# A change to a kernel

A Trainium2 kernel in raw Bass. Each change is traced through the code before it is run; then its result is given, and at the end why.

## The inputs

From the reference program:

~~~python
kernel_name = 'mk_seq_preln_d2_jaxref_r8_e67c14'
~~~

The reference program's inputs, by name, type and shape:

~~~text
L0_attn_tokens: float32 [8, 256, 128]
L0_attn_Wq: float32 [128, 256]
L0_attn_Wkv: float32 [128, 1280]
L0_attn_Wout: float32 [1024, 128]
L0_ffn_w_gate: int32 [384, 128]
L0_ffn_w_up: int32 [384, 128]
L0_ffn_w_down: int32 [128, 384]
L1_attn_W: float32 [128]
L1_attn_U: float32 [128]
L1_attn_time_mix_k: float32 [1, 1, 128]
L1_attn_time_mix_v: float32 [1, 1, 128]
L1_attn_time_mix_r: float32 [1, 1, 128]
L1_attn_Wk: float32 [128, 128]
L1_attn_Wv: float32 [128, 128]
L1_attn_Wr: float32 [128, 128]
L1_attn_Wo: float32 [128, 128]
L1_ffn_router_w: float32 [128, 8]
L1_ffn_router_b: float32 [8]
L1_ffn_w1: float32 [8, 128, 512]
L1_ffn_b1: float32 [8, 512]
L1_ffn_w2: float32 [8, 512, 128]
L1_ffn_b2: float32 [8, 128]
~~~

## The kernel

This version passes the check below. Parts that the changes do not touch are left out, as marked.

~~~python
from contextlib import ExitStack
import concourse.bass as bass
from concourse import mybir
F32 = mybir.dt.float32
BF16 = mybir.dt.bfloat16
F16 = mybir.dt.float16
I32 = mybir.dt.int32
U32 = mybir.dt.uint32
ALU = mybir.AluOpType
ACT = mybir.ActivationFunctionType
AX = mybir.AxisListType
P = 128
BATCH, T = 8, 256
# ... lines 14 to 31 left out
class Chain:
    def __init__(self, eng, sem, base=0):
        self.eng, self.sem, self.base, self.n = eng, sem, base, 0
    def done(self, ins):
# ... lines 36 to 56 left out
def attention_phase(nc, block, x_in, Wq, Wkv, Wout, ident_in, pick_in, sel_in, halves_in, x_res, sem_of, load_next, prepare_next, ahead, wkv):
    with ExitStack() as ctx:
        def sb(name, shape, dt=F32):
            return ctx.enter_context(nc.sbuf_tensor("at_" + name, shape, dt))
        def bank(name, shape=(P, 512)):
            return ctx.enter_context(nc.psum_tensor("at_" + name, list(shape), F32))
        sem = sem_of("at")
# ... lines 64 to 125 left out
        LAST = BATCH - 1
# ... lines 127 to 138 left out
        def _(pe):
            mm = nc.tensor.matmul
# ... lines 141 to 345 left out
        def _(act):
# ... lines 347 to 349 left out
            def copy_xT(b, bank):
# ... lines 351 to 353 left out
                nc.scalar.copy(xnT[b % 2][:, :], bank[:, 0:T]).then_inc(xT_ready, 1)
# ... lines 355 to 363 left out
            def keep_qk(b, s, bank):
# ... lines 365 to 372 left out
                else:
                    for p in range(2):
                        nc.scalar.activation(k[b % 2][p][:, :, :], two, ACT.Copy, scale=halves[:, p:p + 1])
                nc.scalar.activation(sq_qk[:, 2 * s:2 * s + 2, :], two, ACT.Square).then_inc(qk_ready, 1)
            def relu(Q):
                for half in range(2):
# ... lines 379 to 382 left out
                    nc.scalar.activation(attn[n % 4][:, :, :, :].rearrange("p e j t -> p e (j t)"), sim[half][:, :, :],
                                         ACT.Relu).then_inc(relu_ready, 1)
# ... lines 385 to 393 left out
            def copy_norms(n, bank):
# ... lines 395 to 397 left out
                nc.scalar.copy(squares[:, :], bank[:, 0:T]).then_inc(ns_copied, 1)
            def copy_fT(b, bank):
# ... lines 400 to 402 left out
                nc.scalar.copy(fT[:, :], bank[:, :].bitcast(BF16)[:, 0:T]).then_inc(fT_ready, 1)
# ... lines 404 to 407 left out
            def slot(b):
                nxt, far = b + 1 <= LAST, b + 2 <= LAST
# ... lines 410 to 451 left out
            for b in range(BATCH):
                if b == LAST - 1:
                    act.wait_ge(wkv.loaded, 160)
                    nc.scalar.activation(ahead.decay[:, 0:1], wkv.cols[:, 0:1], ACT.Exp).then_inc(ahead.decay_ready, 1)
# ... lines 456 to 459 left out
            copy_fT(LAST - 1, m2)
# ... lines 461 to 467 left out
            tanh(LAST)
            ahead.normalize_f(act, 2)
            ahead.silu_of(act, 1, 1, g_bank)
            copy_fT(LAST, m2)
# ... lines 472 to 478 left out
        def _(dve):
            v = nc.vector
            link = Chain(dve, dve_chain)
            def normalize_x(b):
                if b:
                    dve.wait_ge(tx_done, b)
                for t in range(TPB):
                    at = TPB * b + t
                    last = v.tensor_scalar(xn[:, t, :], xr[:, at, :], mv[:, at, 0:1], rstd[:, at:at + 1], ALU.subtract, ALU.mult)
                last.then_inc(xn_ready, 1)
            def read_norms(n, out_of, qk_of, bank):
# ... lines 490 to 494 left out
                sums_in = bank[:, T:2 * T].rearrange("p (t g c) -> p t g c", t=TPB, g=4)
# ... lines 496 to 524 left out
            def residual(b, bank):
                dve.wait_ge(out_done, b + 1)
                at = x_res[:, b * T:(b + 1) * T]
                v.tensor_tensor(at, at, bank[:, 0:T], ALU.add).then_inc(x1_ready, 1)
# ... lines 529 to 531 left out
            def slot(b):
                nxt, far, old = b + 1 <= LAST, b + 2 <= LAST, b > 1
# ... lines 534 to 543 left out
                if b == LAST:
# ... lines 545 to 555 left out
                if b == LAST:
# ... lines 557 to 562 left out
                if b == LAST - 1:
                    first_statistics(0)
            def first_statistics(c):
                dve.wait_ge(x1_ready, 2 * c + 2)
                ahead.statistics(link, ahead.of_ffn, c * TPC, c)
                link.done(ahead.averages(link, ahead.of_ffn, c * TPC, (c + 1) * TPC))
            def x_stats(first, end):
                for t in range(first, end):
# ... lines 571 to 573 left out
                    link.done(v.bn_stats(stats[:, t, :], xr[:, t, :]))
                link.wait()
                for t in range(first, end):
                    link.done(v.bn_aggr(mv[:, t, :], stats[:, t, :]))
                link.wait()
                var, r = ln_var[:, first:end], rstd[:, first:end]
                link(v.tensor_scalar(var, mv[:, first:end, 1], LN_EPS, None, ALU.add))
# ... lines 581 to 608 left out
            o, last = LAST - 1, LAST
# ... lines 610 to 623 left out
            link.done(ahead.averages(link, ahead.of_mix, 0, TPC))
# ... lines 625 to 635 left out
            link.done(ahead.averages(link, ahead.of_mix, 2 * TPC, 3 * TPC))
# ... lines 637 to 639 left out
        def _(pool):
# ... lines 641 to 658 left out
            def inverse_norms(n, out_of, qk_of):
# ... lines 660 to 665 left out
                link(g.tensor_scalar(y.bitcast(I32), x.bitcast(I32), -0.5, RSQRT_MAGIC, ALU.mult, ALU.add))
                for _ in range(3):
                    link(g.tensor_tensor(a, y, y, ALU.mult))
                    link(g.tensor_tensor(a, a, x, ALU.mult))
                    link(g.tensor_scalar(a, a, -0.5, 1.5, ALU.mult, ALU.add))
                    link(g.tensor_tensor(y, y, a, ALU.mult))
                if qk_of is not None:
# ... lines 673 to 677 left out
                    link.done(g.tensor_tensor(r4[qk_of % 3][:, :, :], r[:, :, 0, :], r[:, :, 0, :], ALU.mult))
                if out_of is not None:
# ... lines 680 to 683 left out
                    link.done(g.tensor_tensor(inv_n[:, :, :], fy, r_qk[out_of % 3][:, :, 0, :], ALU.mult))
                link.wait()
            def factors(b):
# ... lines 687 to 692 left out
                link(g.tensor_tensor(f_rest[:, :, :], f[:, :, :], part[0], ALU.subtract))
                link(g.tensor_copy(part[1], f_rest[:, :, :]))
                g.tensor_tensor(part[2], f_rest[:, :, :], part[1], ALU.subtract).then_inc(f_ready, 1)
            def slot(b):
                nxt = b + 1 <= LAST
# ... lines 698 to 704 left out
            for b in range(BATCH):
                if b == LAST - 1:
                    prepare_next(pool, nc.gpsimd)
                slot(b)
            inverse_norms(BATCH + 2, LAST, None)
            factors(LAST)
        return x1_ready
CHUNKS = 4
# ... lines 713 to 717 left out
class FfnInputs:
    def __init__(self, ctx, nc):
        self.w_int = ctx.enter_context(nc.sbuf_tensor("ff_w_int", [P, 3, HIDDEN], I32))
        self.w_gu = ctx.enter_context(nc.sbuf_tensor("ff_w_gu", [P, 2, HIDDEN], F32))
        self.w_dn = ctx.enter_context(nc.sbuf_tensor("ff_w_dn", [P, HB, P], F32))
# ... lines 723 to 730 left out
    def dequantise(self, pool, g):
        pool.wait_ge(self.loaded, 64)
        g.tensor_scalar(self.w_gu[:, :, :], self.w_int[:, 0:2, :], INT_SCALE, None, ALU.mult).then_inc(self.w_ready, 1)
# ... lines 734 to 739 stand in the diff
        def sb(name, shape):
            return ctx.enter_context(nc.sbuf_tensor("wk_" + name, shape, F32))
# ... lines 742 to 754 left out
    def prepare(self, pool, g):
        pool.wait_ge(self.loaded, 160)
        g.tensor_scalar(self.keep[:, :], self.cols[:, 2:5], -1.0, 1.0, ALU.mult, ALU.add).then_inc(self.prepared, 1)
# ... lines 758 to 765 left out
EXPERTS, EXPERT_HIDDEN, CAPACITY = 8, 512, 320
SLOTS = EXPERTS * CAPACITY
KB = EXPERT_HIDDEN // P
# ... lines 769 to 772 left out
RAISED = float(2 ** 23)
# ... lines 774 to 782 left out
class MoeInputs:
    def __init__(self, ctx, nc):
        def sb(name, shape):
            return ctx.enter_context(nc.sbuf_tensor("mo_" + name, shape, F32))
        self.ident, self.tri32 = sb("ident", [P, P]), sb("tri32", [P, P])
        self.iota, self.tokens = sb("iota", [P, EXPERTS]), sb("tokens", [P, TILES])
        self.rw, self.rb = sb("rw", [P, EXPERTS]), sb("rb", [P, EXPERTS])
# ... lines 790 to 800 left out
    def load(self, sp, a):
        for dst, src in ((self.ident[:, :], a["c_ident"]), (self.rw[:, :], a["router_w"]), (self.tri32[:, :], a["tri"]),
# ... lines 803 to 830 left out
class Ahead:
    def __init__(self, ctx, nc, ffn, x_res):
        def sb(name, shape):
            return ctx.enter_context(nc.sbuf_tensor("ah_" + name, shape, F32))
        def sem(name):
            return ctx.enter_context(nc.semaphore("ah_" + name))
# ... lines 837 to 839 left out
        self.xw, self.xwT = sb("xw", [P, TPC, P]), [sb(f"xwT{i}", [P, CW // T, T + 1]) for i in range(2)]
# ... lines 841 to 856 left out
    def transpose(self, src, xt, done):
        for a in range(TPC):
            last = self.nc.tensor.transpose(xt[:, a * P:(a + 1) * P], src(a), self.ffn.ident[:, :])
        last.then_inc(done, 1)
# ... lines 861 to 866 left out
    def gate(self, pe, c, k, bank):
        pe.wait_ge(self.xfT_ready, c + 1)
        if HB * c + k:
            pe.wait_ge(self.silu_ready, HB * c + k)
        self.nc.tensor.matmul(bank, self.ffn.w_gu[:, 0, k * P:(k + 1) * P], self.xfT[c % 2][:, :], start=True,
                              stop=True).then_inc(self.gate_done, 1)
# ... lines 873 to 878 left out
    def down(self, pe, c, bank):
# ... lines 880 to 882 left out
        for a in range(TPC):
            for k in range(HB):
                done = self.nc.tensor.matmul(bank[:, a * P:(a + 1) * P], self.h[:, k, a * P:(a + 1) * P], self.ffn.w_dn[:, k, :],
                                             start=k == 0, stop=k == HB - 1)
        done.then_inc(self.down_done, 1)
    def normalize(self, dst, c, t, at, done):
        for a in range(TPC):
            n = c * TPC + a
            last = self.nc.scalar.activation(dst(a), self.x_res[:, n * P:(n + 1) * P], ACT.Identity,
                                             bias=t["shift"][:, at + a:at + a + 1], scale=t["rstd"][:, at + a:at + a + 1])
        last.then_inc(done, 1)
# ... lines 894 to 908 left out
    def copy_w(self, act, c, xt):
# ... lines 910 to 912 left out
        self.nc.scalar.copy(self.xwT[c % 2][:, :, 1:T + 1], xt.rearrange("p (b t) -> p b t", t=T)).then_inc(self.xwT_ready, 1)
# ... lines 914 to 918 left out
    def hidden(self, dve, c, k, bank):
        dve.wait_ge(self.silu_ready, HB * c + k + 1)
        dve.wait_ge(self.up_done, HB * c + k + 1)
# ... lines 922 to 930 stand in the diff
    def statistics(self, link, t, at, c):
        for a in range(TPC):
            n = c * TPC + a
            link.done(self.nc.vector.bn_stats(t["stats"][:, at + a, :], self.x_res[:, n * P:(n + 1) * P]))
    def averages(self, link, t, first, end):
        link.wait()
        for a in range(first, end):
            last = self.nc.vector.bn_aggr(t["mv"][:, a, :], t["stats"][:, a, :])
            if a < end - 1:
                link.done(last)
        return last
    def inverse_deviations(self, link, t, first, end, done):
# ... lines 943 to 945 left out
        link(nc.vector.tensor_scalar(var, t["mv"][:, first:end, 1], LN_EPS, None, ALU.add))
        rsqrt(nc, link, rstd, var, a, rstd.bitcast(I32), var.bitcast(I32))
        self.shifts(t, first, end, done)
    def shifts(self, t, first, end, done):
        self.nc.vector.scalar_tensor_tensor(t["shift"][:, first:end], t["mv"][:, first:end, 0], -1.0, t["rstd"][:, first:end],
                                            ALU.mult, ALU.mult).then_inc(done, 1)
class RouteState:
    def __init__(self, ctx, nc):
        def sb(name, shape, dt=F32):
            return ctx.enter_context(nc.sbuf_tensor("ro_" + name, shape, dt))
# ... lines 956 to 958 left out
def mid_phase(nc, block, attended, ahead, wkv, moe, state, x_res, sem_of, load_next):
    with ExitStack() as ctx:
        def sb(name, shape, dt=F32):
            return ctx.enter_context(nc.sbuf_tensor("mi_" + name, shape, dt))
        def bank(name):
            return ctx.enter_context(nc.psum_tensor("mi_" + name, [P, 512], F32))
        sem = sem_of("mi")
        NB = CW // T
        LAST = CHUNKS - 1
        seq = [P, NB, T]
        by_batch = lambda t: t[:, :].rearrange("p (b t) -> p b t", b=NB)
        flat = lambda t: t[:, :, :].rearrange("p b t -> p (b t)")
        full = lambda t: t[:, :, :]
        w, w_old, minus, cols, minus_u = wkv.w, wkv.w_old, wkv.minus, wkv.cols, wkv.minus_u
        decay, xwT = ahead.decay, ahead.xwT
# ... lines 974 to 980 stand in the diff
        e2 = here[:, 1, :, :]
        rows, source, source_ready = state.rows, state.source, state.source_ready
        iota, tokens, rwt, rb = moe.iota, moe.tokens, moe.rw, moe.rb
# ... lines 984 to 991 left out
        prod = sb("prod", [P, 2, WIDE, EXPERTS])
        top, best = (sb(n, [P, WIDE]) for n in ("top", "best"))
        expert = sb("expert", [P, 2, WIDE])
        ln = ahead.of_mix
        seed, eps = sb("seed", [P, 10 * TPC]), sb("eps", [P, 1])
        xt, g_bank, u_bank, yf_bank, v_bank, r_bank, yw_bank, d_bank = (
            bank(n) for n in ("xt", "g", "u", "yf", "v", "r", "yw", "d"))
        ROUTED = ((0, 2 * TPC), (2 * TPC, TILES))
        FINAL = len(ROUTED) - 1
        beyond = sb("beyond", [P, SLOT_TILES])
# ... lines 1002 to 1015 left out
        consts, xm_ready, tm_done, xmT_ready = sem("consts"), sem("xm_ready"), sem("tm_done"), sem("xmT_ready")
        xf_added, xfT_ready, xwT_ready, r_done = ahead.xf_added, ahead.xfT_ready, ahead.xwT_ready, ahead.r_done
# ... lines 1018 to 1024 stand in the diff
        logits_done, shifted, exp_ready = sem("logits_done"), sem("shifted"), sem("exp_ready")
        mask_ready, counts_done, routed, meta_ready = sem("mask_ready"), sem("counts_done"), sem("routed"), sem("meta_ready")
# ... lines 1027 to 1038 left out
            return eng.tensor_scalar(at_lane[r][:, k, t, :], lanes16[:, :], lane_of[r][:, k, t:t + 1], None, ALU.is_equal)
        @block.sync
        def _(sp):
            sp.wait_ge(attended, BATCH)
            load_next(sp)
            own = moe.rows[1:1 + TOKENS, :].rearrange("(p a) d -> p a d", p=P)
            sp.wait_ge(consts, 13)
            for c in range(CHUNKS):
                tiles = slice(c * TPC, (c + 1) * TPC)
                sp.wait_ge(xm_ready, c + 1)
                sp.wait_ge(meta_ready, group_of(c) + 1)
                sp.dma_start(own[:, tiles, :], rows[:, tiles, :]).then_inc(state.rows_stored, 16)
        @block.gpsimd
        def _(pool):
            pool.wait_ge(attended, BATCH)
            g = nc.gpsimd
            g.memset(eps[:, :], LN_EPS).then_inc(consts, 1)
            g.memset(pp[:, :, 0:1], MIN_P).then_inc(consts, 1)
            g.memset(sums[:, :, :, 0:1], 0.0).then_inc(consts, 1)
            moe.make_blanks(g)
            g.memset(ones[:, :], 1.0).then_inc(consts, 1)
            g.memset(one_row[:, :], 1.0).then_inc(consts, 1)
            pool.wait_ge(moe.consts_loaded, 16 * 9)
            g.tensor_scalar(centring[:, :], moe.ident[:, :], -1.0 / P, None, ALU.add).then_inc(consts, 1)
            g.tensor_copy(tri[:, :], moe.tri32[:, :]).then_inc(consts, 1)
            g.tensor_scalar(low_iota[:, :], iota[:, :], -float(EXPERTS), None, ALU.add).then_inc(consts, 1)
            g.tensor_scalar(slot_base[:, :], iota[:, :], float(CAPACITY), RAISED - 1.0, ALU.mult, ALU.add).then_inc(consts, 1)
            g.tensor_copy(lanes16[:, :], moe.lanes[:, :]).then_inc(consts, 1)
            g.tensor_scalar(thresholds[:, :], moe.lanes[:, 0:SLOT_TILES + 1], float(P), RAISED, ALU.mult, ALU.add).then_inc(consts, 1)
            g.tensor_scalar(number[:, :], tokens[:, :], 1.0, None, ALU.add).then_inc(consts, 1)
            g.tensor_copy(rows[:, :, TOKEN], tokens[:, :]).then_inc(consts, 1)
            pool.wait_ge(consts, 13)
            def weigh_tokens(r):
                first, end = ROUTED[r]
                pool.wait_ge(above_ready, r + 1)
                shape = [P, 2, counts[r], SLOT_TILES + 1]
                g.tensor_tensor(above[r][:, :, :, :], above[r][:, :, :, :],
# ... lines 1076 to 1084 left out
        def _(pe):
            mm = nc.tensor.matmul
            def transpose_m(c):
                pe.wait_ge(xw_added, c + 1)
                if c < LAST - 1:
                    pe.wait_ge(xwT_ready, 3 if c == 0 else c + 2)
                elif c < LAST:
# ... lines 1092 to 1095 left out
            def transpose_w(c):
                if c == 2:
                    pe.wait_ge(ahead.silu_ready, HB * LAST + 2)
# ... lines 1099 to 1104 left out
            def project(m, c, dst):
                mm(by_batch(dst), w_old[m][:, :], xwT[c % 2][:, :, 0:T], start=True, stop=False)
                return mm(by_batch(dst), w[m][:, :], xwT[c % 2][:, :, 1:T + 1], start=False, stop=True)
# ... lines 1108 to 1114 left out
            def subtract_max(c):
                pe.wait_ge(pp_ready, c + 1)
                mm(by_batch(d_bank), minus[:, :], pp[:, :, 0:T], start=False, stop=True, skip_group_check=True).then_inc(d_done, 1)
            def project_v(c):
                pe.wait_ge(xwT_ready, c + 1)
                if c:
                    pe.wait_ge(v_used, c)
# ... lines 1122 to 1128 stand in the diff
                pe.wait_ge(ahead.silu_ready, HB * c + max(k - 1, 0))
                mm(bank[:, :], ahead.ffn.w_gu[:, 0, k * P:(k + 1) * P], ahead.xfT[c % 2][:, :], start=True,
                   stop=True).then_inc(ahead.gate_done, 1)
            def up(c, k, bank):
                if bank is yf_bank and formed(c - 1):
                    pe.wait_ge(xf_added, c)
                if bank is yw_bank:
                    pe.wait_ge(xw_added, c - 2)
                else:
                    pe.wait_ge(ahead.h_ready, HB * c + max(k - 1, 0))
                mm(bank[:, :], ahead.ffn.w_gu[:, 1, k * P:(k + 1) * P], ahead.xfT[c % 2][:, :], start=True,
                   stop=True).then_inc(ahead.up_done, 1)
            def output(c):
                pe.wait_ge(rw_ready, c + 1)
# ... lines 1143 to 1149 stand in the diff
                pe.wait_ge(ahead.silu_ready, HB * CHUNKS)
                mm(g_bank[:, 0:EXPERTS], centring[:, :], rwt[:, :], start=True, stop=True).then_inc(centred, 1)
                nc.tensor.transpose(g_bank[:, 2 * P:2 * P + EXPERTS * KB], moe.b1_rows[:, :],
                                    moe.ident[0:EXPERTS * KB, 0:EXPERTS * KB]).then_inc(centred, 1)
            def logit(c):
# ... lines 1155 to 1159 left out
                for a in range(TPC):
                    last = mm(route_bank(group_of(c))[:, at + a, :], xmT[:, a * P:(a + 1) * P], rwc[:, :], start=True, stop=True)
                last.then_inc(logits_done, 1)
            def count_before(r):
# ... lines 1164 to 1166 left out
                mm(place, one_row[0:1, :], slot_base[0:1, :].unsqueeze(1).to_broadcast([1, n, EXPERTS]), start=True, stop=False)
                for earlier in range(r):
                    pe.wait_ge(mask_ready, 2 * earlier + 2)
                    for k in range(2):
                        for t in range(counts[earlier]):
                            mm(place, ones[:, :], hot[earlier][:, k, t:t + 1, :].to_broadcast([P, n, EXPERTS]), start=False, stop=False)
            def count(r):
                n = counts[r]
                place = route_bank(r)
                for k in range(2):
                    pe.wait_ge(mask_ready, 2 * r + k + 1)
                    mm(place, tri[:, :], hot[r][:, k, :, :], start=False, stop=False)
                    for t in range(n - 1):
                        last = mm(place[:, t + 1:n, :], ones[:, :], hot[r][:, k, t:t + 1, :].to_broadcast([P, n - t - 1, EXPERTS]),
                                  start=False, stop=k == 1 and t == n - 2)
                last.then_inc(counts_done, 1)
            def find(r):
# ... lines 1184 to 1188 left out
                for k in range(2):
                    for t in range(counts[r]):
                        if r == FINAL:
                            pe.wait_ge(last_lanes, k * counts[r] + t + 1)
                        last = mm(yf_bank[:, 0:SLOT_TILES + 1], at_lane[r][:, k, t, :], above[r][:, k, t, :], start=r + k + t == 0,
                                  stop=r == FINAL and k == 1 and t == counts[r] - 1, skip_group_check=True)
                last.then_inc(found, 1)
            def stay_busy(n):
                for _ in range(n):
                    mm(yw_bank[:, :], moe.ident[:, :], ahead.xfT[0][:, :], start=True, stop=True)
            project_k(0)
            ahead.gate(pe, 2, 1, g_bank[:, :])
            ahead.gate(pe, 2, 2, g_bank[:, :])
# ... lines 1202 to 1211 left out
            gate(3, 0, g_bank)
# ... lines 1213 to 1215 left out
            gate(3, 1, xt)
# ... lines 1217 to 1219 left out
            up(3, 2, yw_bank)
            gate(3, 2, g_bank)
# ... lines 1222 to 1246 left out
            pe.wait_ge(totals, LAST + 1)
# ... lines 1248 to 1257 left out
        def _(act):
# ... lines 1259 to 1266 left out
            def weigh(c, half):
                act.wait_ge(d_done, c + 1)
                exps = ((full(e1b), full(e2b)), (full(e1), e2))[half]
                below, above = ((decay[:, 0:1], decay[:, 1:2]), (cols[:, 1:2], minus_u[:, :]))[half]
                if c and half:
                    act.wait_ge(totals, c)
                elif c:
                    act.wait_ge(sums_ready, 2 * c)
                for n, (scale, bias) in enumerate(((1.0, below), (-1.0, above))):
                    if c:
                        act.wait_ge(e_ready, 4 * (c - 1) + 2 * half + n + 1)
                    nc.scalar.activation(full(u[2 * half + n]), by_batch(d_bank), ACT.Relu, scale=scale, bias=bias).then_inc(u_ready, 1)
                for n, dst in enumerate(exps):
                    act.wait_ge(u_ready, 4 * c + 2 * half + n + 1)
                    nc.scalar.activation(dst, full(u[2 * half + n]), ACT.Exp, scale=-1.0).then_inc(e_ready, 1)
            def seeds(c):
                first, end = norm_columns(c)
                act.wait_ge(var_ready, c + 1)
                nc.scalar.activation(ln["var"][:, first:end], ln["mv"][:, first:end, 1], ACT.Ln, bias=eps[:, :]).then_inc(log_var, 1)
# ... lines 1286 to 1292 stand in the diff
                act.wait_ge(log_ready, c + 1)
                nc.scalar.activation(full(inv_den), full(inv_den), ACT.Exp, scale=-1.0).then_inc(inv_ready, 1)
# ... lines 1295 to 1309 stand in the diff
                nc.scalar.activation(expd(r), logits[:, 0:n, :], ACT.Exp).then_inc(exp_ready, 1)
            ahead.silu_of(act, 2, 1, g_bank[:, :])
            ahead.silu_of(act, 2, 2, g_bank[:, :])
            nc.scalar.preload_act_table_set("natural_log_exp_and_others")
            act.wait_ge(consts, 3)
            weigh(0, 0)
            ahead.copy_w(act, 1, xt[:, :])
            weigh(0, 1)
# ... lines 1318 to 1341 stand in the diff
            seeds(1)
            copy_m(1)
# ... lines 1344 to 1353 stand in the diff
            copy_m(2)
# ... lines 1355 to 1361 stand in the diff
            normalize_m(3)
        @block.vector
        def _(dve):
            v = nc.vector
            link = Chain(dve, chain)
            tt, stt = v.tensor_tensor, v.scalar_tensor_tensor
            def add_ffn(c):
                ahead.add_ffn(dve, c, yf_bank[:, :])
                dve.wait_ge(xf_added, c + 1)
# ... lines 1371 to 1377 stand in the diff
            def inverse_deviations(c):
                first, end = norm_columns(c)
                var, rstd, a, y = ln["mv"][:, first:end, 1], ln["rstd"][:, first:end], ln["a"][:, first:end], seed[:, first:end]
                dve.wait_ge(seed_ready, c + 1)
                link(stt(a, var, LN_EPS, y, ALU.add, ALU.mult))
                link(stt(a, a, -0.5, y, ALU.mult, ALU.mult))
                link(stt(rstd, a, 1.5, y, ALU.add, ALU.mult))
                ahead.shifts(ln, first, end, ahead.ln_ready)
            def running_max(c):
# ... lines 1387 to 1389 left out
                for b in range(NB):
                    done = v.tensor_tensor_scan(pp[:, b, 1:T + 1], decay[:, 1:2].to_broadcast([P, T]), by_batch(d_bank)[:, b, :],
                                                MIN_P, ALU.add, ALU.max)
                    if b < NB - 1:
                        link.done(done)
                done.then_inc(pp_ready, 1)
            def states(c, between=None):
                dve.wait_ge(e_ready, 4 * c + 2)
                dve.wait_ge(v_done, c + 1)
                link(tt(full(ev), full(e2b), by_batch(v_bank), ALU.mult))
                for n, src in enumerate((ev, e2b)):
                    for b in range(NB):
                        done = v.tensor_tensor_scan(sums[:, n, b, 1:T + 1], e1b[:, b, :], src[:, b, :], 0.0, ALU.mult, ALU.add)
                        if b < NB - 1:
                            link.done(done)
# ... lines 1405 to 1410 stand in the diff
                dve.wait_ge(sums_ready, 2 * c + 2)
                link(tt(past[:, :, :, :], sums[:, :, :, 0:T], e1[:, :, :].unsqueeze(1).to_broadcast([P, 2, NB, T]), ALU.mult))
# ... lines 1413 to 1431 stand in the diff
                r = group_of(c)
                at, to = c * TPC - ROUTED[r][0], (2 * c + 3) * TPC
                own, shape = logits[:, at:at + TPC, :], [P, TPC, EXPERTS]
                dve.wait_ge(logits_done, max(c + 1, 2))
                link(tt(own, route_bank(r)[:, at:at + TPC, :], ln["rstd"][:, to:to + TPC].unsqueeze(2).to_broadcast(shape), ALU.mult))
                link(tt(own, own, rb[:, :].unsqueeze(1).to_broadcast(shape), ALU.add))
            def shift(r):
# ... lines 1439 to 1441 left out
                tt(own, own, top[:, 0:n].unsqueeze(2).to_broadcast(shape), ALU.subtract).then_inc(shifted, 1)
                dve.wait_ge(shifted, r + 1)
            def choose(r):
# ... lines 1445 to 1449 left out
                link(stt(own(cand), own(logits), 0.0, low, ALU.is_equal, ALU.mult))
                for k in range(2):
                    if k:
                        dve.wait_ge(exp_ready, r + 1)
                        dve.wait_ge(mask_ready, 2 * r + 1)
                        link(stt(own(masked), hot[r][:, 0, :, :], -2.0, expd(r), ALU.mult, ALU.add))
                        link(v.reduce_max(best[:, 0:n], own(masked), AX.X))
                        link(tt(own(eq), own(masked), every(best), ALU.is_equal))
                        link(tt(own(cand), own(eq), low, ALU.mult))
                    link(v.tensor_reduce(expert[:, k, 0:n], own(cand), AX.X, ALU.min))
                    tt(hot[r][:, k, :, :], low, every(expert[:, k, :]), ALU.is_equal).then_inc(mask_ready, 1)
                link.done(v.tensor_scalar(limit[r][:, :, :], expert[:, :, 0:n], float(CAPACITY), RAISED + (EXPERTS + 1) * CAPACITY - 1.0,
                                          ALU.mult, ALU.add))
                tt(rows[:, first:end, LOWER], expert[:, 0, 0:n], expert[:, 1, 0:n], ALU.min).then_inc(meta_ready, 1)
            def place(r):
# ... lines 1465 to 1469 left out
                link(tt(prod[:, :, 0:n, :], hot[r][:, :, :, :], route_bank(r).unsqueeze(1).to_broadcast(both), ALU.mult))
                link(v.reduce_sum(every(raw), prod[:, :, 0:n, :], AX.X))
                link(tt(every(over), every(raw), every(limit), ALU.is_gt))
                link(stt(every(place_of), every(over), FAR, every(raw), ALU.mult, ALU.add))
                link.done(v.tensor_scalar(every(lane_of).bitcast(I32), every(place_of).bitcast(I32), RAISED_LANE, None, ALU.bitwise_and))
                tt(above[r][:, :, :, :], every(place_of).unsqueeze(3).to_broadcast(by_tile),
                   thresholds[:, :].unsqueeze(1).unsqueeze(1).to_broadcast(by_tile), ALU.is_ge).then_inc(above_ready, 1)
                link.wait()
                v.tensor_scalar(every(lane_of), every(lane_of), -RAISED, None, ALU.add).then_inc(routed, 1)
# ... lines 1479 to 1482 left out
                            lane_factor(v, r, k, t).then_inc(last_lanes, 1)
            def sources():
                dve.wait_ge(found, len(ROUTED))
                link(v.tensor_copy(beyond[:, :], yf_bank[:, 1:SLOT_TILES + 1]))
                tt(source[:, :], yf_bank[:, 0:SLOT_TILES], beyond[:, :], ALU.subtract).then_inc(source_ready, 1)
            dve.wait_ge(consts, 3)
            running_max(0)
            ahead.statistics(link, ahead.of_ffn, LAST * TPC, LAST)
            link.done(ahead.averages(link, ahead.of_ffn, LAST * TPC, TILES))
            ahead.inverse_deviations(link, ahead.of_ffn, LAST * TPC, TILES, ahead.ln_f_ready)
            states(0)
            total(0)
            ahead.hidden(dve, 2, 0, u_bank[:, :])
            gate(0)
# ... lines 1497 to 1502 left out
            states(1, lambda: inverse_deviations(0))
            total(1)
# ... lines 1505 to 1512 stand in the diff
            dve.wait_ge(consts, 13)
            states(2, lambda: inverse_deviations(1))
            weigh_logits(0)
            weigh_logits(1)
            shift(0)
            choose(0)
            place(0)
            total(2)
            gate(2)
            running_max(3)
# ... lines 1523 to 1530 stand in the diff
            inverse_deviations(3)
            weigh_logits(3)
            shift(1)
# ... lines 1534 to 1536 left out
def moe_phase(nc, block, inputs, state, a, out, x_res, sem_of):
    with ExitStack() as ctx:
        def sb(name, shape, dt=F32):
            return ctx.enter_context(nc.sbuf_tensor("mo_" + name, shape, dt))
        def bank(name):
            return ctx.enter_context(nc.psum_tensor("mo_" + name, [P, 512], F32))
        sem = sem_of("mo")
# ... lines 1544 to 1546 left out
        HALF, PAIR, RING, BANKS, AHEAD = P // 2, 5, 9, 3, 4
        LAST = EXPERTS - 1
# ... lines 1549 to 1577 left out
        def whole(e, n):
            return e % 2 == 1 and n == 0 and e < LAST
        def waits_for_other_half(e, n):
            return e % 2 == 0 and n == 2 and e < LAST - 1
        def buffer(e, n):
            t, at, r, _ = parts(e)[n]
            if e == LAST:
# ... lines 1585 to 1644 left out
        def _(pe):
            mm = nc.tensor.matmul
            def stay_busy(n):
                for _ in range(n):
                    mm(h_bank[1][:, :], ident[:, :], x_res[:, 0:512], start=True, stop=True)
# ... lines 1650 to 1656 left out
            def up(e):
                pe.wait_ge(w1_loaded[e % 2], 16 * (e // 2 + 1))
                pe.wait_ge(xeT_ready, e + 3)
                for k in range(KB):
                    pe.wait_ge(gelu_ready, KB * (e - 1) + k + 1)
                    mm(h_bank[k][:, 0:CAPACITY], w1[e % 2][:, k * P:(k + 1) * P], xeT[:, e * CAPACITY:(e + 1) * CAPACITY],
                       start=True, stop=True).then_inc(up_done, 1)
            def down(e):
                pe.wait_ge(w2_loaded[e % 2], 16 * (e // 2 + 1))
                for n, (_, at, r, slot) in enumerate(parts(e)):
# ... lines 1667 to 1669 left out
                    for k in range(KB):
                        if n == 0:
                            pe.wait_ge(gelu_ready, KB * e + k + 1)
                        done = mm(part_banks[part % BANKS][at:at + r, 0:P], hT[e % 2][:, k, slot:slot + r], w2[e % 2][:, k, :],
                                  start=k == 0, stop=k == KB - 1)
                    done.then_inc(part_done, 1)
            def first_up(n):
                own = slice(n * P, min((n + 1) * P, CAPACITY))
                pe.wait_ge(xeT_ready, n + 1)
                for k in range(KB):
                    done = mm(h_bank[k][:, own], w1[0][:, k * P:(k + 1) * P], xeT[:, own], start=True, stop=True)
                    if n == 2:
                        done.then_inc(up_done, 1)
# ... lines 1683 to 1692 left out
            for e in range(EXPERTS):
                if e:
                    up(e)
                if e < LAST:
# ... lines 1697 to 1699 left out
        def _(act):
            nc.scalar.preload_act_table_set("gelu_and_others")
            for e in range(EXPERTS):
                if e > 1:
                    act.wait_ge(part_done, 3 * (e - 1))
                for k in range(KB):
                    act.wait_ge(up_done, KB * e + k + 1)
                    nc.scalar.activation(hT[e % 2][:, k, :], h_bank[k][:, 0:CAPACITY], ACT.Gelu,
                                         bias=b1[:, KB * e + k:KB * e + k + 1]).then_inc(gelu_ready, 1)
# ... lines 1709 to 1714 left out
        def _(dve):
# ... lines 1716 to 1726 left out
            def gate_and_target(e):
# ... lines 1728 to 1734 left out
                link.done(v.reduce_sum(divisor[:, own], xe[:, own, P:P + EXPERTS], AX.X))
# ... lines 1736 to 1738 left out
                for at, cols, expert in parts_of:
                    link(v.tensor_scalar(later[at, cols], xe[at, cols, LOWER], float(expert - EXPERTS), float(TOKENS), ALU.is_lt, ALU.mult))
# ... lines 1741 to 1743 left out
                v.tensor_tensor(to[:, own], later[:, own], xe[:, own, TOKEN], ALU.add).then_inc(to_ready, 1)
            def last_half():
                t = parts(LAST)[0][0]
                dve.wait_ge(to_ready, LAST)
# ... lines 1748 to 1751 left out
            for e in range(EXPERTS):
                if e < LAST:
                    copy_slots(e + 1)
                bias = b2[:, e * P:(e + 1) * P]
                for n, (t, at, r, _) in enumerate(parts(e)):
# ... lines 1757 to 1759 left out
                    if e < LAST and t >= RING:
                        dve.wait_ge(out_sem, 16 * (t // RING))
                    v.tensor_tensor(rows, part_banks[part % BANKS][at:at + r, 0:P], bias[at:at + r, :], ALU.add).then_inc(part_read, 1)
# ... lines 1763 to 1765 left out
                if e < LAST:
                    gate_and_target(e + 1)
                if e == LAST - 1:
                    last_half()
            for k in range(2):
                for c in range(CHUNKS):
# ... lines 1772 to 1775 left out
                    v.tensor_tensor(x, x, got[:, k, c * TPC:(c + 1) * TPC, :].rearrange("p a d -> p (a d)"), ALU.add).then_inc(
# ... lines 1777 to 1798 left out
        ahead = Ahead(ctx, nc, ffn_inputs, x_res)
# ... lines 1800 to 1816 left out
def kernel(**inputs):
# ... lines 1818 to 1821 left out
    for name, a in inputs.items():
        a = np.asarray(a)
        if name.startswith(("L0_ffn_w_", "L1_attn_W")) and a.ndim == 2:
            a = a.T
# ... lines 1826 to 1833 left out
    out = nc.dram_tensor("out", [BATCH, T, P], F32, kind="ExternalOutput").ap()
    two_layer_program(nc, args, out.rearrange("b t d -> (b t) d"))
    return run_bass_kernel_spmd(nc, [{"in_" + name: a for name, a in arrays.items()}], core_ids=[0]).results[0]["out"]
~~~

## The check

Each version is built for the chip and then run in the instruction-level simulator with its race detector on. The run must end, and the outputs must be finite and agree with the reference within bounds. A version can fail by a data race, a semaphore race, a deadlock, NaN or inf, wrong values, a read of memory that it has not written, or a refusal by the build. The simulator fills memory that was never written with NaN and refuses most reads of bytes that still belong to an earlier tile.

## Change 1, to the kernel above

~~~diff
--- before.py
+++ after.py
@@ -734,6 +734,7 @@
         g.tensor_scalar(self.w_dn[:, :, :].rearrange("p k d -> p (k d)"), self.w_int[:, 2, :], INT_SCALE, None,
                         ALU.mult).then_inc(self.w_ready, 1)
 MIN_P = -1e38
+GATE_LIMIT = float(2 ** 55)
 MIX = ("k", "v", "r")
 class WkvInputs:
     def __init__(self, ctx, nc):
@@ -922,9 +923,9 @@
         if c:
             dve.wait_ge(self.down_done, c)
         self.nc.vector.tensor_tensor(self.h[:, k, :], self.silu[k][:, :], bank, ALU.mult).then_inc(self.h_ready, 1)
-    def add(self, c, y, added):
+    def add(self, c, y, added, op=ALU.add):
         x = self.x_res[:, c * CW:(c + 1) * CW]
-        self.nc.vector.tensor_tensor(x, x, y, ALU.add).then_inc(added, 1)
+        self.nc.vector.tensor_tensor(x, x, y, op).then_inc(added, 1)
     def add_ffn(self, dve, c, bank):
         dve.wait_ge(self.down_done, c + 1)
         self.add(c, bank, self.xf_added)
@@ -974,7 +975,7 @@
         pp = sb("pp", [P, NB, T + 1])
         sums = sb("sums", [P, 2, NB, T + 1])
         u = [sb(f"u{i}", seq) for i in range(4)]
-        e1b, e2b, e1, ev, inv_den, q, rw = (sb(n, seq) for n in ("e1b", "e2b", "e1", "ev", "inv_den", "q", "rw"))
+        e1b, e2b, e1, ev, inv_den, minus_rw = (sb(n, seq) for n in ("e1b", "e2b", "e1", "ev", "inv_den", "minus_rw"))
         soft = sb("soft", [P, CW])
         pair = lambda n: sb(n, [P, 2, NB, T])
         here, past, total_of, scaled = pair("here"), pair("past"), pair("total"), pair("scaled")
@@ -1018,7 +1019,7 @@
         k_done, v_done, d_done = sem("k_done"), sem("v_done"), sem("d_done")
         pp_ready, sums_ready, v_used, totals = sem("pp_ready"), sem("sums_ready"), sem("v_used"), sem("totals")
         u_ready, e_ready = sem("u_ready"), sem("e_ready")
-        gate_part, log_gate, gated = sem("gate_part"), sem("log_gate"), sem("gated")
+        gate_exp, den_ready = sem("gate_exp"), sem("den_ready")
         log_ready, inv_ready, scaled_ready, rw_ready, out_done, xw_added = (
             sem("log_ready"), sem("inv_ready"), sem("scaled_ready"), sem("rw_ready"), sem("out_done"), sem("xw_added"))
         var_ready, log_var, seed_ready = sem("var_ready"), sem("log_var"), sem("seed_ready")
@@ -1122,7 +1123,7 @@
                 project("v", c, v_bank).then_inc(v_done, 1)
             def project_r(c):
                 if c:
-                    pe.wait_ge(rw_ready, c)
+                    pe.wait_ge(gate_exp, c)
                 project("r", c, r_bank).then_inc(r_done, 1)
             def gate(c, k, bank):
                 pe.wait_ge(ahead.xfT_ready, c + 1)
@@ -1143,7 +1144,7 @@
                 if c:
                     pe.wait_ge(xw_added, c)
                 for a in range(TPC):
-                    done = mm(yw_bank[:, a * P:(a + 1) * P], flat(rw)[:, a * P:(a + 1) * P], w["o"][:, :], start=True, stop=True)
+                    done = mm(yw_bank[:, a * P:(a + 1) * P], flat(minus_rw)[:, a * P:(a + 1) * P], w["o"][:, :], start=True, stop=True)
                 done.then_inc(out_done, 1)
             def centre():
                 pe.wait_ge(consts, 13)
@@ -1286,7 +1287,7 @@
                 act.wait_ge(log_var, c + 1)
                 nc.scalar.activation(seed[:, first:end], ln["var"][:, first:end], ACT.Exp, scale=-0.5).then_inc(seed_ready, 1)
             def invert(c):
-                act.wait_ge(totals, c + 1)
+                act.wait_ge(den_ready, c + 1)
                 if c:
                     act.wait_ge(scaled_ready, c)
                 nc.scalar.activation(full(inv_den), total_of[:, 1, :, :], ACT.Ln).then_inc(log_ready, 1)
@@ -1295,15 +1296,8 @@
             def gate(c):
                 act.wait_ge(r_done, c + 1)
                 if c:
-                    act.wait_ge(log_gate, c)
-                nc.scalar.activation(soft[:, :], r_bank[:, :], ACT.Abs).then_inc(gate_part, 1)
-                act.wait_ge(gate_part, 3 * c + 1)
-                nc.scalar.activation(soft[:, :], soft[:, :], ACT.Exp, scale=-1.0).then_inc(gate_part, 1)
-                act.wait_ge(gate_part, 3 * c + 2)
-                nc.scalar.activation(soft[:, :], soft[:, :], ACT.Ln, bias=1.0).then_inc(gate_part, 1)
-            def open_gate(c):
-                act.wait_ge(log_gate, c + 1)
-                nc.scalar.activation(r_bank[:, :], r_bank[:, :], ACT.Exp).then_inc(gated, 1)
+                    act.wait_ge(den_ready, c)
+                nc.scalar.activation(soft[:, :], r_bank[:, :], ACT.Exp, scale=-1.0).then_inc(gate_exp, 1)
             def exp_logits(r):
                 n = ROUTED[r][1] - ROUTED[r][0]
                 act.wait_ge(shifted, r + 1)
@@ -1318,24 +1312,22 @@
             gate(0)
             ahead.normalize_f(act, 3)
             invert(0)
-            open_gate(0)
             ahead.copy_f(act, 3, xt[:, :])
             weigh(1, 0)
             weigh(1, 1)
             seeds(0)
+            gate(1)
             ahead.silu_of(act, 3, 0, g_bank[:, :])
             ahead.silu_of(act, 3, 1, xt[:, :])
             ahead.normalize_w(act, 2)
             ahead.silu_of(act, 3, 2, g_bank[:, :])
             ahead.copy_w(act, 2, xt[:, :])
             nc.scalar.preload_act_table_set("natural_log_exp_and_others")
-            gate(1)
             act.wait_ge(centred, 2)
             nc.scalar.copy(rwc[:, :], g_bank[:, 0:EXPERTS]).then_inc(rwc_ready, 1)
             nc.scalar.copy(moe.b1[:, :], g_bank[:, 2 * P:2 * P + EXPERTS * KB]).then_inc(rwc_ready, 1)
             copy_m(0)
             invert(1)
-            open_gate(1)
             weigh(2, 0)
             weigh(2, 1)
             normalize_m(0)
@@ -1344,10 +1336,9 @@
             ahead.normalize_w(act, 3)
             ahead.copy_w(act, 3, xt[:, :])
             exp_logits(0)
+            gate(2)
             normalize_m(1)
-            gate(2)
             invert(2)
-            open_gate(2)
             weigh(3, 0)
             weigh(3, 1)
             seeds(2)
@@ -1355,7 +1346,6 @@
             gate(3)
             normalize_m(2)
             invert(3)
-            open_gate(3)
             copy_m(3)
             seeds(3)
             exp_logits(1)
@@ -1371,7 +1361,7 @@
                 ahead.statistics(link, ln, 2 * c * TPC, c)
             def add_output(c):
                 dve.wait_ge(out_done, c + 1)
-                ahead.add(c, yw_bank[:, :], xw_added)
+                ahead.add(c, yw_bank[:, :], xw_added, ALU.subtract)
                 dve.wait_ge(xw_added, c + 1)
                 ahead.statistics(link, ln, (2 * c + 3) * TPC, c)
                 ahead.averages(link, ln, *norm_columns(c)).then_inc(var_ready, 1)
@@ -1405,6 +1395,16 @@
                     done.then_inc(sums_ready, 1)
                     if n == 0 and between:
                         between()
+            def last_total(c):
+                dve.wait_ge(e_ready, 4 * c + 4)
+                dve.wait_ge(sums_ready, 2 * c + 2)
+                link(tt(past[:, 1, :, :], sums[:, 1, :, 0:T], full(e1), ALU.mult))
+                link(tt(total_of[:, 1, :, :], past[:, 1, :, :], e2, ALU.add))
+                gate(c)
+                tt(here[:, 0, :, :], e2, by_batch(v_bank), ALU.mult).then_inc(v_used, 1)
+                link(tt(past[:, 0, :, :], sums[:, 0, :, 0:T], full(e1), ALU.mult))
+                dve.wait_ge(v_used, c + 1)
+                tt(total_of[:, 0, :, :], past[:, 0, :, :], here[:, 0, :, :], ALU.add).then_inc(totals, 1)
             def total(c):
                 dve.wait_ge(e_ready, 4 * c + 4)
                 tt(here[:, 0, :, :], e2, by_batch(v_bank), ALU.mult).then_inc(v_used, 1)
@@ -1413,19 +1413,20 @@
                 dve.wait_ge(v_used, c + 1)
                 tt(total_of[:, :, :, :], past[:, :, :, :], here[:, :, :, :], ALU.add).then_inc(totals, 1)
             def gate(c):
-                dve.wait_ge(gate_part, 3 * c + 3)
-                stt(r_bank[:, :], r_bank[:, :], 0.0, soft[:, :], ALU.min, ALU.subtract).then_inc(log_gate, 1)
+                dve.wait_ge(gate_exp, c + 1)
+                link(v.tensor_scalar(soft[:, :], soft[:, :], GATE_LIMIT, 1.0, ALU.min, ALU.add))
+                if c < LAST:
+                    dve.wait_ge(totals, c + 1)
+                tt(total_of[:, 1, :, :], total_of[:, 1, :, :], by_batch(soft), ALU.mult).then_inc(den_ready, 1)
             def finish(c):
                 dve.wait_ge(inv_ready, c + 1)
                 dve.wait_ge(totals, c + 1)
                 tt(scaled[:, :, :, :], total_of[:, :, :, :], inv_den[:, :, :].unsqueeze(1).to_broadcast([P, 2, NB, T]),
                    ALU.mult).then_inc(scaled_ready, 1)
                 dve.wait_ge(scaled_ready, c + 1)
-                link(stt(full(q), scaled[:, 1, :, :], -2.0, scaled[:, 0, :, :], ALU.add, ALU.mult))
-                dve.wait_ge(gated, c + 1)
                 if c:
                     dve.wait_ge(out_done, c)
-                stt(full(rw), full(q), -1.0, by_batch(r_bank), ALU.mult, ALU.mult).then_inc(rw_ready, 1)
+                stt(full(minus_rw), scaled[:, 1, :, :], -2.0, scaled[:, 0, :, :], ALU.add, ALU.mult).then_inc(rw_ready, 1)
             def shape_of(r):
                 return [P, ROUTED[r][1] - ROUTED[r][0], EXPERTS]
             def weigh_logits(c):
@@ -1505,8 +1506,8 @@
             ahead.hidden(dve, 3, 0, u_bank[:, :])
             ahead.hidden(dve, 3, 1, yf_bank[:, :])
             ahead.hidden(dve, 3, 2, yw_bank[:, :])
+            gate(1)
             running_max(2)
-            gate(1)
             finish(1)
             add_ffn(3)
             add_output(1)
@@ -1523,8 +1524,7 @@
             finish(2)
             add_output(2)
             states(3, lambda: inverse_deviations(2))
-            total(3)
-            gate(3)
+            last_total(3)
             finish(3)
             weigh_logits(2)
             add_output(3)
~~~

### Trace

1. Hunks in order.
 - `GATE_LIMIT` = 2^55 is added.
 - `Ahead.add` gets `op=ALU.add`.
 - Buffers `q`, `rw` become `minus_rw`, one [P, NB, T] tile fewer.
 - Semaphores `gate_part`, `log_gate`, `gated` become `gate_exp`, `den_ready`.
 - `project_r` waits on `gate_exp` instead of `rw_ready`; `output` reads `minus_rw`.
 - `invert` waits on `den_ready`.
 - ACT `gate` is one Exp from `r_bank` to `soft`; `open_gate` and its four calls go.
 - ACT `gate(1)` moves before `silu_of(3, 0)`, `gate(2)` before `normalize_m(1)`.
 - `add_output` subtracts. `last_total` is new.
 - DVE `gate` multiplies `total_of[:, 1]` by `soft`; `finish` loses a multiply.
 - DVE `gate(1)` moves before `running_max(2)`; `total(3)`, `gate(3)` become `last_total(3)`.

2. Is the algebra kept? Formerly rw = -(s1-2)·s0·sigmoid(r), with s = total/den. Now den' = total1·(1+exp(-r)), s0 = total0·inv and s1 = den'·inv, near 1. `minus_rw` = (s1-2)·s0 = -total0/den'. That is minus the old gated value, with the same one-step correction of `inv_den`. `tensor_tensor(x, x, y, op)` with subtract gives x - y, so the sign returns. `add_ffn` calls `self.add(c, bank, self.xf_added)`, so it keeps the addition.

3. Can a range break? `soft` passes through min 2^55, then +1. An overflowing Exp would be clamped before any multiply. Every chunk's running maximum is subtracted, so the exponential weights are at most 1 and `total_of[:, 1]` is at most a few hundred. The product stays near 2^63, far below the fp32 limit, and its inverse near 2^-63 is normal. The denominator is never near 0, since one of the two weights is 1. NaN finds no entry.

4. Operands. `by_batch(soft)` views [P, CW] as [P, NB, T], equal to `total_of[:, 1, :, :]`. All SBUF, fp32. In `last_total`, `full(e1)`, `e2` and `past[:, 1]` agree in shape; `e2` is `here[:, 1, :, :]`. `by_batch(v_bank)` is the only PSUM input of its instruction. ACT reads `r_bank` in PSUM, and the two-input PSUM rule is not touched. `gate` is called inside `last_total` before its `def`, but the name is resolved when `last_total(3)` runs.

5. `r_bank`. PE `project("r", c, r_bank)` increments `r_done`; ACT waits `r_done` c+1, reads, and increments `gate_exp` on that activation. PE c=1 waits `gate_exp` 1, c=3 waits 3. DVE no longer touches the bank in the printed lines. The Trainium skill's page on PSUM asks for guards by bank; each pair here is ordered by engine-attached increments.

6. `soft`. Trip 0: ACT writes, `gate_exp` 1; DVE waits 1, rewrites through `link`, then the multiply reads it and increments `den_ready` to 1. Trip 1: ACT waits `den_ready` 1 before overwriting. Trip 3: waits 3. DVE's next rewrite waits `gate_exp` c+1, which follows that wait. No pair is loose.

7. `total_of` for c=0,1,2. `total(c)` writes both halves and increments `totals`; `gate(c)` waits `totals` c+1 before reading half 1 in place. That matters, since the Trainium skill's VectorE page says the DRAIN does not make a same-engine read-after-write safe. ACT's Ln waits `den_ready` c+1. `finish(c)` on DVE waits `inv_ready` c+1, which ACT raises only after `den_ready` c+1, so the in-place product has landed; `totals` covers half 0. `total(1)` could overwrite while Ln of chunk 0 reads? `finish(c-1)` waits `inv_ready` c; `finish(1)` is printed before `states(2)` and `finish(2)` before `states(3)`. The line of `finish(0)` lies in left-out code, untouched by the diff.

8. `last_total(3)`. `past[:, 1]` is written by a linked multiply; the previous reader, `total(2)`, was closed by `gate(2)`'s wait on `totals` 3. `total_of[:, 1]` is linked, so `gate(3)` may skip `totals`; waiting there would have hung, as `totals` 4 comes later. `soft` is linked, and the product raises `den_ready` to 4. Then `here[:, 0]` is written, `v_used` 4; `past[:, 0]` linked; `dve.wait_ge(v_used, c + 1)`; the sum goes to `total_of[:, 0]`, `totals` 4. ACT may run Ln on half 1 meanwhile, on disjoint bytes. `finish(3)` waits `inv_ready` 4 and `totals` 4, covering both halves. `v_done` 4 was waited in `states(3)`. PE's `pe.wait_ge(totals, LAST + 1)` now fires after `v_bank`'s last read and after `gate_exp` 4, so it frees at least what it freed.

9. `scaled` and `minus_rw`. `finish` formerly ended its read of `scaled` under a `link`; now the read is the instruction that raises `rw_ready`. Can `finish(c+1)` overwrite `scaled` before it completes? `add_output(c)` waits `out_done` c+1, and PE issues `output(c)` after `rw_ready` c+1; for c=1 and 2 `add_output` is printed before the next `finish`. `minus_rw` itself is guarded by `dve.wait_ge(out_done, c)`. `inv_den`'s overwrite waits `scaled_ready` c.

10. Weights. `weigh(c, 1)` overwrites `e1` and `e2` after `totals` c; `gate` does not read either, so the later `den_ready` is not needed.

11. Deadlock, chunk 0. ACT gate(0) needs `r_done` 1; DVE gate(0) comes after `total(0)`; ACT `invert(0)` waits `den_ready` 1. Between them `normalize_f(3)` uses `ln_f_ready`, produced before `states(0)`. It advances.

12. Deadlock, chunk 1. ACT gate(1) now precedes `silu_of(3, 0)`. It needs `den_ready` 1 (given) and `r_done` 2. `project_r(1)` waits `gate_exp` 1; it reads `xwT` of chunk 1, copied early. If PE issued it behind `gate(3, 2, g_bank)`, whose wait is `silu_ready` 3·3+1 = 10, there would be a cycle. The call's line is among left-out lines, not guessed at; `output(0)` must precede `up(3, 2, yw_bank)`, which waits `xw_added` 1, so PE finishes chunk 0 before that place. No printed line shows a cycle. On DVE, `hidden(3, 2)` precedes `gate(1)` and needs ACT beyond gate(1), which needs nothing later from DVE. The gate(1) now ahead of `running_max(2)` then waits on ACT only for an already issued Exp.

13. Chunks 2 and 3. `exp_logits(0)` needs `shifted` 1, before `total(2)` on DVE; `choose(0)` gets `exp_ready` 1; then ACT gate(2) needs `den_ready` 2, given by DVE gate(1). `gate_exp` 3 meets DVE gate(2), then `invert(2)` gets `den_ready` 3. For chunk 3, `seeds(2)` needs `var_ready` 3 from `add_output(2)`, before `states(3)`; gate(3) needs `den_ready` 3; `invert(3)` gets `den_ready` 4 inside `last_total`. No cycle.

14. Tables. Gate(1)'s Exp stands after `seeds(0)`, in the exp/ln stretch before the silus. The Trainium skill's ScalarE page says the compiler back end places a load before each activation that needs one, so the move costs no correctness.

15. Weighing. No race, bad operand or wrong sign appears. The riskiest new access is the in-place product on `total_of[:, 1]`, closed by `dve.wait_ge(totals, c + 1)` for early chunks and by the `link` in `last_total` for the last. The residual doubt is the PE position of `project_r(1)` against the earlier ACT gate(1), which would show as a hang. The forecast is a pass.

Verdict before the run: it passes the check (chance of passing: 81 in 100).

### Result

The version produced NaN or inf.

~~~text
NonfiniteError: dt.float32@mi_r_set:[[512, 128], [1, 512]]_acted has 6325 nonfinite elements, 9.65118408203125%
~~~

## Trying a fix

The message gives 6325 nonfinite values, 9.65 % of 128 x 512 = 65536, in a result with `_acted` in its name, on the `mi_r` bank. That is most likely the activation output of ACT `gate`: the change made it `Exp` of -`r_bank` with no bound. A gate input below about -88.7 takes the exponential past the fp32 limit. The infinity is refused where it arises, so `GATE_LIMIT`, applied later by DVE with `ALU.min`, cannot help; step 3 accepted that overflow. The old `Abs` kept every exponent at or below 0. A repair must bound the argument before `Exp`. Doing so on ACT leaves the DVE and PE order alone: y = max(r/32 + 1, 0), then exp(-32y), at most 1. DVE multiplies by e^32 and adds 1, restoring 1 + exp(min(-r, 32)). One function serves all four chunks.

~~~diff
--- before.py
+++ after.py
@@ -735,5 +735,6 @@
                         ALU.mult).then_inc(self.w_ready, 1)
 MIN_P = -1e38
-GATE_LIMIT = float(2 ** 55)
+GATE_DEPTH = 32.0
+GATE_LIMIT = 2.718281828459045 ** GATE_DEPTH
 MIX = ("k", "v", "r")
 class WkvInputs:
@@ -1020,5 +1021,5 @@
         pp_ready, sums_ready, v_used, totals = sem("pp_ready"), sem("sums_ready"), sem("v_used"), sem("totals")
         u_ready, e_ready = sem("u_ready"), sem("e_ready")
-        gate_exp, den_ready = sem("gate_exp"), sem("den_ready")
+        gate_part, gate_exp, den_ready = sem("gate_part"), sem("gate_exp"), sem("den_ready")
         log_ready, inv_ready, scaled_ready, rw_ready, out_done, xw_added = (
             sem("log_ready"), sem("inv_ready"), sem("scaled_ready"), sem("rw_ready"), sem("out_done"), sem("xw_added"))
@@ -1298,5 +1299,7 @@
                 if c:
                     act.wait_ge(den_ready, c)
-                nc.scalar.activation(soft[:, :], r_bank[:, :], ACT.Exp, scale=-1.0).then_inc(gate_exp, 1)
+                nc.scalar.activation(soft[:, :], r_bank[:, :], ACT.Relu, scale=1.0 / GATE_DEPTH, bias=1.0).then_inc(gate_part, 1)
+                act.wait_ge(gate_part, c + 1)
+                nc.scalar.activation(soft[:, :], soft[:, :], ACT.Exp, scale=-GATE_DEPTH).then_inc(gate_exp, 1)
             def exp_logits(r):
                 n = ROUTED[r][1] - ROUTED[r][0]
@@ -1415,5 +1418,5 @@
             def gate(c):
                 dve.wait_ge(gate_exp, c + 1)
-                link(v.tensor_scalar(soft[:, :], soft[:, :], GATE_LIMIT, 1.0, ALU.min, ALU.add))
+                link(v.tensor_scalar(soft[:, :], soft[:, :], GATE_LIMIT, 1.0, ALU.mult, ALU.add))
                 if c < LAST:
                     dve.wait_ge(totals, c + 1)
~~~

`Exp` now sees only arguments at or below 0, so it cannot overflow, and the factor stays below about 8e13. `gate_part` orders the in-place `Exp`; `gate_exp` still rises once per chunk, after the bank was read. The semaphore count returns to its old value, and `bias=1.0` was already used. Rounding of r/32 + 1 costs about 2e-6 relative. The main risk is a hang or race beyond the point where the first run stopped. Chance of passing: 82 in 100.

The patched version passed the check.

The run confirms that bounding the argument ahead of `Exp` removes the infinity and that no hang or race lay behind it; the patched version was not run on a chip. The patch cures the fault. It gives up the single activation per chunk: a second one and a third gate semaphore return, and the gate's value is floored near e^-32 instead of 2^-55. The hunks were not tested apart.

## Why change 1 failed

The deciding rule is that an infinity in an activation's result fails there, even if the next instruction would bound it. The check lists "NaN or inf" without saying where; the message places it at an activation's result. Before the change, `open_gate` too exponentiated a value of at most 0.

A chip would probably be unharmed, if its minimum turns an infinity into 2^55. That is not run.

The trace in hindsight. Step 3 went wrong: "An overflowing Exp would be clamped before any multiply", closed with "NaN finds no entry". It saw the overflow and asked only whether the final product stays finite. It assumed that an infinity between two instructions is allowed, although the check lists "NaN or inf" as a failure of its own.

The size of r is not printed, but the limit of 2^55 and the removed `ACT.Abs` both guard against a large negative r.

Step 15 repeats the error by ranking the in-place product as the riskiest access and leaving only a hang as doubt; the run of the patched version, which leaves the PE order alone, met no hang. The patched version keeps the `gate_exp` counts of steps 5 and 6, one per chunk, and orders its extra activation by `gate_part`.

To carry over. When a rewrite replaces exp of a bounded argument by exp of a raw value with a clamp behind it, check the exponential's own output for overflow: under this check a later minimum comes too late, and where the output can overflow the argument has to be bounded first.
